# A change to a kernel

A Trainium2 kernel in raw Bass. Each change is traced through the code before it is run; then its result is given, and at the end why.

## The inputs

The reference program's inputs, by name, type and shape:

~~~text
x: float32 [4, 512, 512]
ctx_2048: float32 [4, 512, 512]
g_xattn: float32 [2]
g_ffn: float32 [2]
L0_xattn_Wi: float32 [1536, 16]
L0_xattn_bi: float32 [16]
L0_xattn_Wf: float32 [1536, 16]
L0_xattn_bf: float32 [16]
L0_xattn_ln_scale: float32 [512]
L0_ffn_gate_cp: float32 [8134]
L0_ffn_up_cp: float32 [8134]
L0_ffn_down_cp: float32 [8134]
L1_ffn_gate_w: float32 [2048, 512]
L1_ffn_up_w: float32 [2048, 512]
L1_ffn_down_w: float32 [512, 2048]
~~~

## The kernel

This version passes the check below. Parts that the changes do not touch are left out, as marked.

~~~python
from contextlib import ExitStack
import concourse.bass as bass
from concourse import mybir
import numpy as np
F32 = mybir.dt.float32
F16 = mybir.dt.float16
BF16 = mybir.dt.bfloat16
U32 = mybir.dt.uint32
U8 = mybir.dt.uint8
I32 = mybir.dt.int32
ALU = mybir.AluOpType
ACT = mybir.ActivationFunctionType
# ... lines 13 to 15 left out
P = 128
B, S, D = 4, 512, 512
NC = S // P
KD = D // P
TILES = B * NC
# ... lines 21 to 23 left out
INTER = 2048
KI = INTER // P
def scoped(nc, used):
    def sem(name):
        used.append(nc.alloc_semaphore(name))
        return used[-1]
# ... lines 30 to 32 left out
        self.eng, self.sem, self.it, self.per, self.n = eng, sem, it, per, 0
# ... lines 34 to 65 left out
    sem = scoped(nc, used)
# ... lines 67 to 84 left out
    ST = sb("ST", [P, NC, 6])
    MV = sb("MV", [P, B, NC, 2])
    SD = sb("SD", [P, B, NC])
    RS = sb("RS", [P, NC])
# ... lines 89 to 93 left out
    EPS = sb("EPS", [P, 3])
    T = [ps("T0")]
# ... lines 96 to 110 left out
    consts_in, tanh_ready, eps_ready = sem("a_consts_in"), sem("a_tanh"), sem("a_eps")
# ... lines 112 to 269 left out
            def spread(b):
                act.wait_ge(vr_ready, 2 * b + 2)
                nc.scalar.activation(VR[:, :], VR[:, :], ACT.Sqrt, scale=1.0 / DH, bias=EPS[:, 2:3]).then_inc(sv_ready, 1)
# ... lines 273 to 313 left out
            def transposes(b, first):
                for n in range(8 * b + first, 8 * b + first + 4):
                    src = xn_room[b % 2] if first == 0 else ctx_room[b]
                    if first:
                        pe.wait_ge(ctx_in[b], 16)
                    if n >= 6:
                        pe.wait_ge(t_taken, n - 5)
                    for c in range(NC):
                        if n % 8 == 0:
                            pe.wait_ge(xn_ready, b * NC + c + 1)
                        last = pe.transpose(ring[n % 6][:, c * P:(c + 1) * P], src[:, c, (n % 4) * P:(n % 4 + 1) * P], idf)
                    last.then_inc(t_ready, 1)
# ... lines 326 to 652 left out
RUNS = N_FLAT // P
RC = RUNS // P
SUB = 512
POLY = 4
# ... lines 657 to 664 left out
CLASSES = 8
PIECES = 5
# ... lines 667 to 671 left out
NF = N_RAW + MOMS
ROWS_C = INTER // CLASSES
def row_classes():
# ... lines 675 to 680 left out
    for c in range(CLASSES):
        rows = np.sort(by_knot[c * ROWS_C:(c + 1) * ROWS_C])
# ... lines 683 to 696 left out
CT_HIGH, CT_LOW, CT_AGAIN, CT_ROWS = 0, 32, 64, 64 + PIECES * POLY
def stacked(select):
    high = select.astype(np.float16)
    low = (select - high.astype(np.float64)).astype(np.float16)
    out = np.zeros((CT_ROWS, select.shape[1]), np.float16)
    for at, part in ((CT_HIGH, high), (CT_LOW, high), (CT_AGAIN, low)):
        out[at:at + PIECES * POLY] = part
    return out
def class_constants():
# ... lines 706 to 709 left out
    moments = np.zeros((D, CLASSES, 32))
    for c, (rows, knots, centre, regions, raw) in enumerate(row_classes()):
        at = slice(c * ROWS_C, (c + 1) * ROWS_C)
        phase = t[rows * D] - i[rows * D]
        for p in range(PIECES):
# ... lines 715 to 720 left out
            high = value[3].astype(np.float16).astype(np.float64)
# ... lines 722 to 732 left out
    moments = moments.reshape(KD, P, CLASSES * 32).transpose(1, 0, 2)
    index = ROW_ORDER.reshape(INTER // P, P).T
# ... lines 735 to 739 left out
def class_windows(cps):
    _, i = spline_grid()
    base = i.reshape(INTER, D)[ROW_ORDER, 0]
    at = np.clip(base[:, None] - 1 + np.arange(2 * POLY)[None, :], 0, N_CTRL - 1)
# ... lines 744 to 752 left out
def spline_constants():
    t, i = spline_grid()
    first = np.arange(RUNS) * P
# ... lines 756 to 769 left out
def windows(cp):
    _, i = spline_grid()
    base = i[np.arange(RUNS) * P][down_order()]
    at = np.clip(base[None, :] - 1 + np.arange(5)[:, None], 0, N_CTRL - 1)
    return np.ascontiguousarray(np.asarray(cp)[at].reshape(5, P, RC).transpose(1, 0, 2))
class SplineCoefficients:
    def __init__(self, nc, A, SCL, CO, scratch, stack):
        def sb(name, shape, dt=F32):
            return stack.enter_context(nc.sbuf_tensor(name, shape, dt))
        self.A, self.SCL, self.CO, self.scratch = A, SCL, CO, scratch
# ... lines 780 to 789 left out
        self.loaded, self.mx_ready, self.all_max, self.parts_ready, self.parts_stored, self.own = (
            nc.alloc_semaphore("k_" + n) for n in ("loaded", "mx", "all_max", "parts", "parts_stored", "own"))
    def load(self, sp):
        sp.dma_start(self.WIN[:, :, :], self.A["spline_windows"]).then_inc(self.loaded, 16)
        sp.dma_start(self.COEF[:, :, :, :],
                     self.A["spline_coefs"].rearrange("p (q m f) -> p q m f", q=2, m=4)).then_inc(self.loaded, 16)
        sp.dma_start(self.CPW[:, :, :, :], self.A["class_windows"]).then_inc(self.loaded, 16)
        sp.dma_start(self.CCOEF[:, :, :, :, :], self.A["class_coefs"].rearrange(
            "p (q n m k) -> p q n m k", q=PIECES, n=INTER // P, m=POLY)).then_inc(self.loaded, 16)
    def store(self, sp):
        sp.wait_ge(self.parts_ready, 3)
        for part in range(3):
# ... lines 802 to 807 left out
    def vector_steps(self, v):
        WIN, CPW, COEF, CCOEF, TMP, CF, CO, PB, MX, MXA, SC, SCL = (
# ... lines 810 to 814 left out
        v.wait_ge(self.loaded, 64)
# ... lines 816 to 819 left out
        for piece in range(2):
# ... lines 821 to 842 left out
        for t in range(2):
            step(v.tensor_scalar(CO[:, t, :, :], CO[:, t, :, :], SC[:, t:t + 1], None, ALU.mult))
# ... lines 845 to 849 left out
        step(v.tensor_tensor(CF[:, :, :, :], CF[:, :, :, :], PB[:, 0, :, :, :], ALU.subtract))
        v.tensor_copy(PB[:, 1, :, :, :], CF[:, :, :, :]).then_inc(parts_ready, 1)
        v.wait_ge(parts_ready, 2)
        yield
        step(v.tensor_tensor(CF[:, :, :, :], CF[:, :, :, :], PB[:, 1, :, :, :], ALU.subtract))
        v.tensor_copy(PB[:, 2, :, :, :], CF[:, :, :, :]).then_inc(parts_ready, 1)
CLASS_UNITS = 2 * INTER // SUB
# ... lines 857 to 868 stand in the diff
    sem = nc.alloc_semaphore
    NAT = sb("NAT", [P, KI, 2, D], F16)
    PW = sb("PW", [24, P])
    PWB = sb("PWB", [24, P], BF16)
    SEL = sb("SEL", [CT_ROWS, 2, CLASSES, NF], F16)
    CT = sb("CT", [CT_ROWS, 2, INTER], F16)
    MKC = sb("MKC", [NF, INTER // 4], I32)
    RH = W2[0:24, :, :, :].rearrange("p k a c -> p (k a c)").bitcast(BF16).rearrange("p (q a c) -> p q a c", q=RUNS // QW, a=2)
    MK = sb("MK", [P, RUNS // 4], I32)
    WF = sb("WF", [P, 4, SUB])
    ST = sb("STW", [P, TILES, 6])
    SD = sb("SDW", [P, TILES])
# ... lines 881 to 932 stand in the diff
            for u in range(UNITS_W):
                pool.wait_ge(wh_ready, u + 1)
                pool.tensor_tensor(weights(u, 1), WF[0:rows(u), u % 4, :], weights(u, 0), ALU.subtract).then_inc(wl_ready, 1)
        @block.scalar
        def _(act):
# ... lines 938 to 1073 stand in the diff
BLK = 32
QT = 1024
QTILES = D * INTER // (P * QT)
def rounded(v, own, src, val, mag, inv, nb):
    blocks = lambda a: a.rearrange("p (n k) -> p n k", k=BLK)
    wide = lambda a: a.unsqueeze(2).to_broadcast([P, nb, BLK])
    own.inc(v.tensor_tensor(blocks(val), blocks(src), wide(inv), ALU.mult))
    own.wait()
# ... lines 1082 to 1089 left out
    own.inc(v.tensor_tensor(val, val, mag, ALU.subtract))
# ... lines 1091 to 1105 left out
class WeightPeaks:
    def __init__(self, nc, A, AM, MXA, stack):
        self.raw, self.AM, self.MXA = A["ffn1_weights"], AM, MXA
        self.VAL = stack.enter_context(nc.sbuf_tensor("VALP", [P, 2, QT], F32))
        self.MX = stack.enter_context(nc.sbuf_tensor("MXQ", [P, 3], F32))
        self.raw_loaded = [nc.alloc_semaphore(f"p_raw{i}") for i in range(2)]
        self.peak_ready, self.mx_ready, self.all_max = (nc.alloc_semaphore("p_" + n) for n in ("peak", "mx", "all_max"))
# ... lines 1113 to 1129 left out
STEPS = KI
# ... lines 1131 to 1141 left out
    turned, last = [], -1
    for e in ended:
        last = max(e + 2, last + 1)
# ... lines 1145 to 1150 left out
class WeightQuantiser:
# ... lines 1152 to 1154 left out
    def place(self, nc, A, store, stack):
# ... lines 1156 to 1161 left out
        sem = nc.alloc_semaphore
# ... lines 1163 to 1167 left out
    def load(self, sp, n):
        if n >= Q_SLOTS:
            sp.wait_ge(self.ql_ready, n - Q_SLOTS + 1)
        sp.dma_start(self.VAL[:, n % Q_SLOTS, :], self.raw[n]).then_inc(self.raw_loaded[n % Q_SLOTS], 16)
# ... lines 1172 to 1177 left out
    def scales(self, v):
        n = [0]
        def step(ins):
            n[0] += 1
            ins.then_inc(self.scale_own, 1)
            v.wait_ge(self.scale_own, n[0])
        v.wait_ge(self.all_max, 1)
        step(v.tensor_scalar(self.MXA[:, :], self.MXA[:, :], 1e-30, None, ALU.max))
        step(v.tensor_scalar(self.SCQ[:, :].bitcast(U32), self.MXA[:, :].bitcast(U32), 0x7F800000, None, ALU.bitwise_and))
        step(v.reciprocal(self.SC[:, :], self.SCQ[:, :]))
        step(v.tensor_scalar(self.SC[:, :], self.SC[:, :], 8192.0, None, ALU.mult))
        step(v.tensor_scalar(self.AM[:, :, :], self.AM[:, :, :], 1.0 / 448.0, 1e-30, ALU.mult, ALU.max))
# ... lines 1190 to 1221 left out
    def low(self, pool, n):
        pool.wait_ge(self.qh_ready, n + 1)
        pool.tensor_tensor(self.Q[:, n % 2, 1, :], self.VAL[:, n % Q_SLOTS, :], self.Q[:, n % 2, 0, :],
                           ALU.subtract).then_inc(self.ql_ready, 1)
    def high(self, act, n):
        act.wait_ge(self.val_ready, n + 1)
        if n >= 2:
            act.wait_ge(self.stored[n % 2], 16 * (n // 2))
        self.nc.scalar.copy(self.Q[:, n % 2, 0, :], self.VAL[:, n % Q_SLOTS, :]).then_inc(self.qh_ready, 1)
    def turn(self, pe, n, banks, idh):
        pe.wait_ge(self.ql_ready, n + 1)
        for part in range(2):
            out = banks[part][:, :].bitcast(F16)
            for j in range(QT // P):
                at = j * P if n // QTILES < 2 else (j % KD) * 2 * P + (j // KD) * P
                last = pe.transpose(out[:, j * P:(j + 1) * P], self.Q[:, n % 2, part, at:at + P], idh)
            last.then_inc(self.tw_ready, 1)
    def turned(self, act, n, banks):
        for part in range(2):
            act.wait_ge(self.tw_ready, 2 * n + part + 1)
            self.nc.scalar.copy(self.Q[:, n % 2, part, :], banks[part][:, :].bitcast(F16)).then_inc(self.tw_taken, 1)
# ... lines 1243 to 1245 left out
class Features:
    def __init__(self, nc, A, X, MV, RS, idf, kept, stack):
        def sb(name, shape, dt=F32):
            return stack.enter_context(nc.sbuf_tensor(name, shape, dt))
        self.nc, self.A, self.X, self.MV, self.RS, self.idf, self.kept_at = nc, A, X, MV, RS, idf, kept
        self.XN = sb("XN0", [P, NC, D])
        self.XQ = sb("XQ0", [P, 2, KD, S], F16)
        self.MQ = sb("MQ0", [P, 2, 2, S], F16)
        self.CM = sb("CM0", [P, KD, CLASSES * 32], F16)
        self.F = [sb(f"F0{i}", [P, 2, CLASSES, S], F16) for i in range(2)]
        (self.cm_loaded, self.xq_kept, self.mq_kept, self.xn_ready, self.t_ready, self.xh_ready, self.xl_ready,
         self.m_ready, self.mh_ready, self.ml_ready) = (nc.alloc_semaphore("c_" + n) for n in (
             "cm", "xq_kept", "mq_kept", "xn", "t", "xh", "xl", "m", "mh", "ml"))
        self.f_loaded = [nc.alloc_semaphore(f"c_f{i}") for i in range(2)]
        self.taken = None
    def load(self, sp):
        sp.dma_start(self.CM[:, :, :], self.A["class_moments"].rearrange("p (k f) -> p k f", k=KD)).then_inc(self.cm_loaded, 16)
# ... lines 1263 to 1268 left out
    def keep_elements(self, sp, b):
        sp.wait_ge(self.xl_ready, b * KD + KD)
        sp.dma_start(self.kept_at[b % 2, 0:D].rearrange("(k p) a s -> p a k s", p=P), self.XQ[:, :, :, :]).then_inc(self.xq_kept, 16)
    def near_elements(self, sp, b):
        sp.wait_ge(self.xq_kept, 16 * (b + 1))
        for r in range(WINDOWS - 1):
            self.elements(sp, b, r)
    def keep_moments(self, sp, b):
        sp.wait_ge(self.ml_ready, b * 2 + 2)
        sp.dma_start(self.kept_at[b % 2, D:FEATURE_ROWS].rearrange("(m p) a s -> p m a s", p=P),
                     self.MQ[:, :, :, :]).then_inc(self.mq_kept, 16)
    def near_moments(self, sp, b):
        sp.wait_ge(self.mq_kept, 16 * (b + 1))
        self.elements(sp, b, WINDOWS - 1)
        sp.dma_start(self.F[b % 2][N_RAW:NF, :, :, :], self.kept_at[b % 2, D:FEATURE_ROWS].rearrange(
            "(c f) a s -> f a c s", f=32)[0:MOMS]).then_inc(self.f_loaded[b % 2], 16)
    def in_place(self, pe, b):
        pe.wait_ge(self.f_loaded[b % 2], 16 * (WINDOWS + 1) * (b // 2 + 1))
    def norm(self, v, b, cs):
        for c in cs:
            if b:
                v.wait_ge(self.t_ready, b * KD)
            n = b * NC + c
            v.tensor_scalar(self.XN[:, c, :], self.X[:, n, :], self.MV[:, n, 0:1], self.RS[:, n:n + 1],
                            ALU.subtract, ALU.mult).then_inc(self.xn_ready, 1)
    def high(self, act, b, ks, T):
        for k in ks:
            act.wait_ge(self.t_ready, b * KD + k + 1)
            self.nc.scalar.activation(self.XQ[:, 0, k, :], T[k % 2][:, :], ACT.Copy, scale=XS).then_inc(self.xh_ready, 1)
    def low(self, v, b, ks, T):
        for k in ks:
# ... lines 1300 to 1311 stand in the diff
    def t_free(self, pe):
# ... lines 1313 to 1335 stand in the diff
    sem = nc.alloc_semaphore
    F = features.F
    HL = sb("HL0", [P, KI, S], F16)
    HH = sb("HH0", [P, KI, S], F16)
    SG = sb("SG0", [P, 2, S])
    HM = sb("HM0", [P, 2, S])
    DS = sb("DS0", [P, 4])
    T, GU = ([stack.enter_context(nc.psum_tensor(f"F{n}{i}", [P, 512], F32)) for i in range(2)] for n in ("T", "G"))
    DN = [stack.enter_context(nc.psum_tensor(f"FD{i}", [P, 512], F32)) for i in range(NC)]
    w2_loaded = [sem(f"c_w2{i}") for i in range(2)]
    (g_ready, u_ready, sg_ready, hm_ready, hh_ready, hl_ready, dn_ready, x_added, ds_ready) = (sem("c_" + n) for n in (
        "g", "u", "sg", "hm", "hh", "hl", "dn", "x_added", "ds"))
    def pair(b, i):
        return ((GU, DN[0:2], DN[2:4])[i % 3]) if b == 0 else GU
    def stage_tiles(s):
        return range(sum(STAGE_TILES[0:s]), sum(STAGE_TILES[0:s + 1]))
    with nc.Block() as block:
        @block.sync
        def _(sp):
            sp.wait_ge(nat_stored, 16 * (KI // 4))
# ... lines 1356 to 1375 left out
        def _(pool):
            def step(b, i):
                pool.wait_ge(hh_ready, b * KI + i + 1)
                pool.tensor_tensor(HL[:, KI - 1 - i, :], HM[:, i % 2, :], HH[:, i, :], ALU.subtract).then_inc(hl_ready, 1)
            pool.wait_ge(idx_loaded, 16)
            pool.wait_ge(nat_stored, 16 * (KI // 4))
            for i in range(KI):
                pool.indirect_dma_start(W2[:, i, :, :].rearrange("p a c -> p (a c)"), None, natural,
                                        bass.IndirectOffsetOnAxis(ap=IDX[:, i:i + 1], axis=0)).then_inc(w2_loaded[2 * i // KI], 16)
            for s in range(STAGES):
                for i in range(STEPS):
                    at = s * STEPS + i
# ... lines 1388 to 1396 left out
        def _(act):
            def silu(b, i):
# ... lines 1399 to 1401 left out
                nc.scalar.activation(SG[:, i % 2, :], pair(b, i)[0][:, :], ACT.Silu, scale=DS[:, 0:1]).then_inc(sg_ready, 1)
            def high(b, i):
                act.wait_ge(hm_ready, b * KI + i + 1)
                nc.scalar.copy(HH[:, i, :], HM[:, i % 2, :]).then_inc(hh_ready, 1)
            act.wait_ge(ds_ready, 5)
            for i in range(KI):
                silu(0, i)
                if i:
                    high(0, i - 1)
            high(0, KI - 1)
            for s in range(STAGES):
                for i in range(STEPS):
                    at = s * STEPS + i
                    for n in range(Q_TILES):
                        if TURN_STEP[n] + 1 == at:
                            quantiser.turned(act, n, T)
                    if s + 2 < B:
                        if i == PREP_HOOKS[0] + 1:
                            features.high(act, s + 2, range(0, 2), T)
# ... lines 1421 to 1427 stand in the diff
                    if s + 1 < B:
                        silu(s + 1, i)
                        high(s + 1, i)
        @block.tensor
        def _(pe):
            def gate_up(b, i):
                c = i // (ROWS_C // P)
                banks, before = pair(b, i), 3 if b == 0 else 1
                rows, cols = slice(0, NF), slice(i * P, (i + 1) * P)
                if b or i >= before:
                    pe.wait_ge(sg_ready, b * KI + i - before + 1)
                for t in range(2):
                    if t == 1 and (b or i >= before):
                        pe.wait_ge(hm_ready, b * KI + i - before + 1)
                    for n, (lhs, rhs) in enumerate(((0, 0), (0, 1), (1, 0))):
                        last = pe.matmul(banks[t][:, :], GW[rows, t, lhs, cols], F[b % 2][rows, rhs, c, :],
# ... lines 1444 to 1455 left out
            for s in range(STAGES):
                for i in range(STEPS):
                    at = s * STEPS + i
# ... lines 1459 to 1469 left out
                    else:
                        c, part = divmod(i, 4)
                        if part == 0:
                            pe.wait_ge(x_added, (s - 1) * NC + c + 1)
                        for j in range(4 * part, 4 * part + 4):
                            if c == 0:
                                pe.wait_ge(hl_ready, s * KI + j + 1)
                            down(s, c, j)
                    if s + 2 < B:
                        if i == PREP_HOOKS[0]:
                            features.transposes(pe, s + 2, range(0, 2), T)
# ... lines 1481 to 1487 stand in the diff
                            quantiser.turn(pe, n, T, idh)
                            features.taken = quantiser.tw_taken, 2 * n + 2
        @block.vector
        def _(v):
            n_own = [0]
            def own(ins):
                n_own[0] += 1
                ins.then_inc(ds_ready, 1)
                v.wait_ge(ds_ready, n_own[0])
            def gated(b, i):
# ... lines 1498 to 1501 left out
                v.scalar_tensor_tensor(out=HM[:, i % 2, :], in0=pair(b, i)[1][:, :], scalar=DS[:, 1:2], in1=SG[:, i % 2, :],
                                       op0=ALU.mult, op1=ALU.mult).then_inc(hm_ready, 1)
            def low(i):
                v.wait_ge(hh_ready, i + 1)
                if i == KI // 2:
                    v.wait_ge(nat_stored, 16 * (KI // 4))
                v.tensor_tensor(HL[:, KI - 1 - i, :], HM[:, i % 2, :], HH[:, i, :], ALU.subtract).then_inc(hl_ready, 1)
# ... lines 1509 to 1518 left out
            chunks = quantiser.rounding(v)
            for i in range(KI):
                gated(0, i)
                if i:
                    low(i - 1)
            low(KI - 1)
            for s in range(STAGES):
                for i in range(STEPS):
                    at = s * STEPS + i
                    if s + 2 < B:
                        if i < 2:
                            features.norm(v, s + 2, range(2 * i, 2 * i + 2))
                        if i == PREP_HOOKS[0] + 1:
                            features.low(v, s + 2, range(0, 2), T)
# ... lines 1533 to 1539 stand in the diff
                        if i == STEPS - 1:
                            for c in range(NC):
                                add(s, c)
                        gated(s + 1, i)
                    elif i % 4 == 3:
                        add(s, i // 4)
AH, AC = 8, 64
# ... lines 1547 to 1555 left out
class Normaliser:
    def __init__(self, nc, X, stack, banks):
        def sb(name, shape, dt=F32):
            return stack.enter_context(nc.sbuf_tensor(name, shape, dt))
        self.X = X
# ... lines 1561 to 1567 left out
        (self.sum_ready, self.all_ready, self.r_ready, self.rep_taken, self.o_taken, self.x_added) = (
            nc.alloc_semaphore("d_" + n) for n in ("sum", "all", "r", "rep_taken", "o_taken", "x_added"))
    def spread(self, sp, g):
        sp.wait_ge(self.r_ready, g + 1)
        for q in range(2):
            if g:
                sp.wait_ge(self.rep_taken, 2 * g + q - 1)
            for par in range(2):
                row = 64 * q + 32 * par
                for at in range(AC * par, AC * (par + 1), 32):
                    sp.dma_start(self.RB[at:at + 32, q, :], self.R4[row:row + 32, :]).then_inc(self.rep_in[q], 16)
# ... lines 1579 to 1589 left out
    def inverse_sums(self, v, g):
# ... lines 1591 to 1594 left out
        v.reciprocal(self.R4[:, :], self.TB[:, :]).then_inc(self.r_ready, 1)
# ... lines 1596 to 1601 left out
class Tokens:
    def __init__(self, nc, X, idh, stack):
        def sb(name, shape, dt=F32):
            return stack.enter_context(nc.sbuf_tensor(name, shape, dt))
        self.nc, self.X, self.idh = nc, X, idh
        self.ROOM = sb("ROOM3", [P, NC, D])
        self.XN, self.XV, self.XM = (self.ROOM[:, i, :] for i in range(3))
        self.XQ = self.ROOM[:, 3, :].bitcast(F16).rearrange("p (a d) -> p a d", a=2)
# ... lines 1610 to 1614 left out
        self.ST = sb("ST3", [P, 6])
        self.MV = sb("MV3", [P, 2])
        self.SD = sb("SD3", [P, 1])
        self.EPS = sb("EPS3", [P, 1])
# ... lines 1619 to 1624 left out
    def high(self, act, tt):
        act.wait_ge(self.xv_ready, tt + 1)
        self.nc.scalar.copy(self.XQ[:, 0, :], self.XV).then_inc(self.xh_ready, 1)
# ... lines 1628 to 1633 left out
        for part in range(2):
# ... lines 1635 to 1637 left out
    def moments(self, v, tt):
        own = Tally(v, self.s_own, tt, S_OWN)
        own.inc(v.bn_stats(self.ST[:, :], self.X[:, ds(tt, 1), :]))
        own.wait()
        v.sem_inc(self.passed, 1)
        v.bn_aggr(self.MV[:, :], self.ST[:, :]).then_inc(self.mv_ready, 1)
        own.done()
    def prepare(self, v, tt):
        own = Tally(v, self.x_own, tt, X_OWN)
        XN, XV, XM, XA, XI, SD = self.XN, self.XV, self.XM, self.XA, self.XI, self.SD
# ... lines 1648 to 1669 left out
def attention_phase(nc, A, X, tg, idf, store, WH1, WL1, norm, tokens, stack):
    def sb(name, shape, dt=F32):
        return stack.enter_context(nc.sbuf_tensor(name, shape, dt))
    sem = nc.alloc_semaphore
# ... lines 1674 to 1680 left out
    ST = sb("ST2", [P, NC, 6])
    MV = sb("MV2", [P, NC, 2])
    SD = sb("SD2", [P, NC])
    RS = sb("RS2", [P, NC])
    NB = sb("NB2", [P, NC])
    EPS = tokens.EPS
    CM = sb("CM2", [P, B, 8])
# ... lines 1688 to 1706 left out
    half = [slice(0, AC), slice(AC, P)]
# ... lines 1708 to 1751 left out
            def low(b, cs):
                pool.wait_ge(qh_ready, b + 1)
                ins = pool.tensor_tensor(Q2[:, b % 2, 1, cs, :], XN[:, cs, :], Q2[:, b % 2, 0, cs, :], ALU.subtract)
                if cs.stop == NC:
                    ins.then_inc(ql_ready, 1)
# ... lines 1757 to 1813 left out
            def high(b, cs):
                act.wait_ge(xn_ready, b + 1)
                ins = nc.scalar.copy(Q2[:, b % 2, 0, cs, :], XN[:, cs, :])
                if cs.stop == NC:
                    ins.then_inc(qh_ready, 1)
# ... lines 1819 to 2019 left out
            def low(b, cs):
                v.wait_ge(cs_ready, b + 1)
                v.wait_ge(kh_ready, b + 1)
                ins = v.scalar_tensor_tensor(out=K2[:, b % 2, 1, cs, :], in0=CTX[b % 2][:, cs, :], scalar=CM[:, b, 4:5],
                                             in1=K2[:, b % 2, 0, cs, :], op0=ALU.mult, op1=ALU.subtract)
                if cs.stop == NC:
                    ins.then_inc(kl_ready, 1)
# ... lines 2027 to 2101 left out
    sem = nc.alloc_semaphore
# ... lines 2103 to 2116 left out
    T = [stack.enter_context(nc.psum_tensor(f"HT{i}", [P, 2, 4, P], F16)) for i in range(2)]
# ... lines 2118 to 2345 left out
        X = top.enter_context(nc.sbuf_tensor("X", [P, TILES, D], F32))
# ... lines 2347 to 2354 left out
        CO = top.enter_context(nc.sbuf_tensor("CO", [P, 2, INTER // P, PIECES * POLY], F32))
        store = nc.dram_tensor("quantised_weights", [Q_TILES, 2, P, QT], F16).ap()
        scratch = nc.dram_tensor("spline_scratch", [3, 2, 4, RUNS], BF16).ap()
        features_kept = nc.dram_tensor("features_kept", [2, FEATURE_ROWS, 2, S], F16).ap()
        natural = nc.dram_tensor("down_weights", [INTER, 2 * D], F16).ap()
# ... lines 2360 to 2373 left out
            nat_stored = nc.alloc_semaphore("nat_stored")
            IDX = weights.enter_context(nc.sbuf_tensor("IDX", [P, KI], I32))
            idx_loaded = nc.alloc_semaphore("idx_loaded")
# ... lines 2377 to 2412 left out
~~~

## The check

Each version is built for the chip and then run in the instruction-level simulator with its race detector on. The run must end, and the outputs must be finite and agree with the reference within bounds. A version can fail by a data race, a semaphore race, a deadlock, NaN or inf, wrong values, a read of memory that it has not written, or a refusal by the build. The simulator fills memory that was never written with NaN and refuses most reads of bytes that still belong to an earlier tile.

## Change 1, to the kernel above

~~~diff
--- before.py
+++ after.py
@@ -857,12 +857,15 @@
 DOWN_UNITS = RUNS // SUB
 UNITS_W = CLASS_UNITS + DOWN_UNITS
 QW = 2048
-MOMENT_UNIT = 3
-STATS_UNITS = (0, 1, 2, 4, 13, 15, 16, 17, 18, 19, 20, 21)
-SPREAD_UNIT = 5
-NORM_UNITS = (6, 7)
-SPLIT_UNITS = (9, 11)
-MOMENT_UNIT_1 = 14
+CHUNKS = 2 * INTER // SUB
+CHUNK_TURNS = (0, 1, 4, 7)
+TURNS = UNITS_W + CHUNKS // 2
+TURN_OF = [n for n in range(TURNS) if n not in CHUNK_TURNS]
+TURN_X = {4: (0, 0), 5: (0, 1), 6: (0, 2), 7: (0, 3), 16: (1, 0), 17: (1, 1), 18: (1, 2), 19: (1, 3)}
+MOMENT_X = {10: (0, 0, 0), 11: (0, 0, 1), 12: (0, 1, 0), 13: (0, 1, 1), 22: (1, 0, 0), 23: (1, 0, 1), 24: (1, 1, 0), 25: (1, 1, 1)}
+NORM_X = {1: ((0, 0), (0, 1)), 2: ((0, 2), (0, 3)), 12: ((1, 0),), 13: ((1, 1),), 14: ((1, 2),), 15: ((1, 3),)}
+STATS_X = {5: 4, 6: 5, 8: 6, 9: 7, 14: 8, 15: 9, 16: 10, 17: 11, 18: 12, 19: 13, 20: 14, 21: 15}
+SPREAD_X = {0: (0, NC), 11: (NC, 2 * NC), 23: (2 * NC, TILES)}
 def spline_phase(nc, A, X, CO, MV, RS, GW, W2, idf, scratch, natural, nat_stored, IDX, idx_loaded, features, quantiser, used, stack):
     def sb(name, shape, dt=F32):
         return stack.enter_context(nc.sbuf_tensor(name, shape, dt))
@@ -881,52 +884,56 @@
     EPS = sb("EPSW", [P, 1])
     PS = [stack.enter_context(nc.psum_tensor(f"SP{i}", [P, SUB], F32)) for i in range(6)]
     T = [stack.enter_context(nc.psum_tensor(f"ST{i}", [P, SUB], F32)) for i in range(2)]
-    loaded, pw_ready, rh_loaded = sem("b_loaded"), sem("b_pw"), sem("b_rh")
-    (ct_zero, ct_ready, ct_high, ct_rest, pp_ready, wf_copied, wf_selected, wh_ready, wl_ready, st_ready, mv_ready,
+    loaded, pw_loaded, pw_ready = sem("b_loaded"), sem("b_pw_loaded"), sem("b_pw")
+    rh_loaded = [sem(f"b_rh{q}") for q in range(RUNS // QW)]
+    (ct_zero, ct_high, ct_rest, filled, emptied, wf_copied, wf_selected, wh_ready, wl_ready, st_ready, mv_ready,
      sd_ready, eps_ready) = (sem("b_" + n) for n in (
-         "ct_zero", "ct", "ct_high", "ct_rest", "pp", "wf_copied", "wf_selected", "wh", "wl", "st", "mv", "sd", "eps"))
-    CHUNKS = 2 * INTER // SUB
+         "ct_zero", "ct_high", "ct_rest", "filled", "emptied", "wf_copied", "wf_selected", "wh", "wl", "st", "mv", "sd", "eps"))
     nc.clear_and_free_semaphores(used)
-    def chunk(j):
-        return PS[j % 6]
-    def unit(u):
-        return PS[2 * ((u + 1) % 3)], PS[2 * ((u + 1) % 3) + 1]
+    def banks(n):
+        return PS[2 * (n % 3)], PS[2 * (n % 3) + 1]
     def rows(u):
-        return NF if u < CLASS_UNITS else P
+        return P if u < DOWN_UNITS else NF
     def weights(u, part):
-        if u < CLASS_UNITS:
-            t, g = divmod(u, INTER // SUB)
-            return GW[0:NF, t, part, g * SUB:(g + 1) * SUB]
-        return NAT[:, u - CLASS_UNITS, part, :]
+        if u < DOWN_UNITS:
+            return NAT[:, u, part, :]
+        t, g = divmod(u - DOWN_UNITS, INTER // SUB)
+        return GW[0:NF, t, part, g * SUB:(g + 1) * SUB]
+    def chunk(n, half):
+        j = 2 * CHUNK_TURNS.index(n) + half
+        t, g = divmod(j, INTER // SUB)
+        return j, t, g
     with nc.Block() as block:
         @block.sync
         def _(sp):
-            sp.dma_start(SEL[:, :, :, :], A["class_select"].rearrange("r (a c f) -> r a c f", a=2, c=CLASSES)).then_inc(loaded, 16)
-            sp.dma_start(MKC[:, :], A["class_second"]).then_inc(loaded, 16)
-            sp.dma_start(PW[:, :], A["spline_powers"]).then_inc(loaded, 16)
-            features.load(sp)
+            sp.dma_start(PW[:, :], A["spline_powers"]).then_inc(pw_loaded, 16)
             for q in range(RUNS // QW):
                 cols = slice(q * QW, (q + 1) * QW)
                 for n, (part, _) in enumerate(PARTS):
                     sp.dma_start(RH[4 * n:4 * n + 4, q, :, :],
-                                 scratch[part, :, :, cols].rearrange("a m c -> m a c")).then_inc(rh_loaded, 16)
+                                 scratch[part, :, :, cols].rearrange("a m c -> m a c")).then_inc(rh_loaded[q], 16)
                 sp.dma_start(MK[:, q * QW // 4:(q + 1) * QW // 4],
-                             A["spline_second"][:, q * QW // 4:(q + 1) * QW // 4]).then_inc(rh_loaded, 16)
+                             A["spline_second"][:, q * QW // 4:(q + 1) * QW // 4]).then_inc(rh_loaded[q], 16)
+            features.load(sp)
+            sp.dma_start(SEL[:, :, :, :], A["class_select"].rearrange("r (a c f) -> r a c f", a=2, c=CLASSES)).then_inc(loaded, 16)
+            sp.dma_start(MKC[:, :], A["class_second"]).then_inc(loaded, 16)
+            sp.dma_start(IDX[:, :], A["class_rows"]).then_inc(idx_loaded, 16)
+            def keep_down(k):
+                sp.wait_ge(wl_ready, k + 4)
+                sp.dma_start(natural.rearrange("(k p) c -> p k c", p=P)[:, k:k + 4, :],
+                             NAT[:, k:k + 4, :, :].rearrange("p k a c -> p k (a c)")).then_inc(nat_stored, 16)
             features.keep_elements(sp, 0)
+            keep_down(0)
             features.near_elements(sp, 0)
+            keep_down(4)
             features.keep_moments(sp, 0)
             features.near_moments(sp, 0)
-            sp.dma_start(IDX[:, :], A["class_rows"]).then_inc(idx_loaded, 16)
-            for k in range(0, KI, 4):
-                sp.wait_ge(wl_ready, CLASS_UNITS + k + 4)
-                sp.dma_start(natural.rearrange("(k p) c -> p k c", p=P)[:, k:k + 4, :],
-                             NAT[:, k:k + 4, :, :].rearrange("p k a c -> p k (a c)")).then_inc(nat_stored, 16)
-                if k == 0:
-                    features.keep_elements(sp, 1)
-                    features.near_elements(sp, 1)
-                elif k == 4:
-                    features.keep_moments(sp, 1)
-                    features.near_moments(sp, 1)
+            keep_down(8)
+            keep_down(12)
+            features.keep_elements(sp, 1)
+            features.near_elements(sp, 1)
+            features.keep_moments(sp, 1)
+            features.near_moments(sp, 1)
         @block.gpsimd
         def _(pool):
             pool.memset(CT[:, :, :], 0.0).then_inc(ct_zero, 1)
@@ -938,136 +945,148 @@
             def high(u):
                 act.wait_ge(wf_selected, u + 1)
                 nc.scalar.copy(weights(u, 0), WF[0:rows(u), u % 4, :]).then_inc(wh_ready, 1)
+            u = 0
             act.wait_ge(eps_ready, 1)
-            act.wait_ge(mv_ready, NC)
-            nc.scalar.activation(SD[:, 0:NC], MV[:, 0:NC, 1], ACT.Sqrt, bias=EPS[:, 0:1]).then_inc(sd_ready, 1)
-            act.wait_ge(ct_zero, 1)
-            for j in range(CHUNKS):
-                act.wait_ge(ct_ready, j + 1)
-                t, g = divmod(j, INTER // SUB)
-                nc.scalar.copy(CT[CT_HIGH:CT_HIGH + PIECES * POLY, t, g * SUB:(g + 1) * SUB],
-                               chunk(j)[0:PIECES * POLY, :]).then_inc(ct_high, 1)
-            features.high(act, 0, range(0, KD), T)
-            for u in range(UNITS_W):
-                act.wait_ge(pp_ready, u + 1)
-                if u >= 4:
-                    act.wait_ge(wl_ready, u - 3)
-                nc.scalar.copy(WF[0:rows(u), u % 4, :], unit(u)[0][0:rows(u), :]).then_inc(wf_copied, 1)
-                if u:
-                    high(u - 1)
-                if u == MOMENT_UNIT:
-                    features.high_moments(act, 0, T)
-                if u == SPREAD_UNIT:
-                    act.wait_ge(mv_ready, 2 * NC)
-                    nc.scalar.activation(SD[:, NC:2 * NC], MV[:, NC:2 * NC, 1], ACT.Sqrt, bias=EPS[:, 0:1]).then_inc(sd_ready, 1)
-                if u in SPLIT_UNITS:
-                    half = SPLIT_UNITS.index(u)
-                    if half == 0:
+            for n in range(TURNS):
+                act.wait_ge(filled, n + 1)
+                if n in CHUNK_TURNS:
+                    act.wait_ge(ct_zero, 1)
+                    for half in range(2):
+                        j, t, g = chunk(n, half)
+                        nc.scalar.copy(CT[CT_HIGH:CT_HIGH + PIECES * POLY, t, g * SUB:(g + 1) * SUB],
+                                       banks(n)[half][0:PIECES * POLY, :]).then_inc(ct_high, 1)
+                else:
+                    if u >= 4:
+                        act.wait_ge(wl_ready, u - 3)
+                    nc.scalar.copy(WF[0:rows(u), u % 4, :], banks(n)[0][0:rows(u), :]).then_inc(wf_copied, 1)
+                    if u:
+                        high(u - 1)
+                    u += 1
+                if n in SPREAD_X:
+                    first, end = SPREAD_X[n]
+                    act.wait_ge(mv_ready, end)
+                    nc.scalar.activation(SD[:, first:end], MV[:, first:end, 1], ACT.Sqrt, bias=EPS[:, 0:1]).then_inc(sd_ready, 1)
+                if n in TURN_X:
+                    b, k = TURN_X[n]
+                    if b and k == 0:
                         act.wait_ge(features.xq_kept, 16)
-                    features.high(act, 1, range(2 * half, 2 * half + 2), T)
-                if u == MOMENT_UNIT_1:
-                    act.wait_ge(features.mq_kept, 16)
-                    features.high_moments(act, 1, T)
+                    features.high(act, b, [k], T)
+                if n in MOMENT_X:
+                    b, m, part = MOMENT_X[n]
+                    if part:
+                        if b and m == 0:
+                            act.wait_ge(features.mq_kept, 16)
+                        features.high_moments(act, b, [m], T)
             high(UNITS_W - 1)
-            act.wait_ge(mv_ready, TILES)
-            nc.scalar.activation(SD[:, 2 * NC:TILES], MV[:, 2 * NC:TILES, 1], ACT.Sqrt, bias=EPS[:, 0:1]).then_inc(sd_ready, 1)
         @block.tensor
         def _(pe):
-            for j in range(CHUNKS):
-                t, g = divmod(j, INTER // SUB)
-                if j >= 6:
-                    pe.wait_ge(ct_rest, 2 * (j - 5))
-                for n in range(SUB // P):
-                    last = pe.transpose(chunk(j)[0:PIECES * POLY, n * P:(n + 1) * P], CO[:, t, g * (SUB // P) + n, :], idf)
-                last.then_inc(ct_ready, 1)
-            features.transposes(pe, 0, range(0, 2), T)
-            features.transposes(pe, 0, range(2, 4), T)
-            pe.wait_ge(loaded, 16 * 3)
-            for u in range(UNITS_W):
-                banks = unit(u)
-                if u == MOMENT_UNIT - 1:
-                    pe.wait_ge(features.cm_loaded, 16)
-                    features.moments(pe, 0, T)
-                if u in SPLIT_UNITS:
-                    half = SPLIT_UNITS.index(u)
-                    features.transposes(pe, 1, range(2 * half, 2 * half + 2), T)
-                if u == MOMENT_UNIT_1:
-                    features.moments(pe, 1, T)
-                if u >= 3:
-                    pe.wait_ge(wf_selected, u - 2)
-                if u < CLASS_UNITS:
-                    t, g = divmod(u, INTER // SUB)
-                    pe.wait_ge(ct_rest, (8, 12, 16)[min(u, 2)])
+            u = 0
+            for n in range(TURNS):
+                if n in TURN_X:
+                    b, k = TURN_X[n]
+                    features.transposes(pe, b, [k], T)
+                if n in MOMENT_X:
+                    b, m, part = MOMENT_X[n]
+                    if b == m == part == 0:
+                        pe.wait_ge(features.cm_loaded, 16)
+                    features.moments(pe, b, m, range(2 * part, 2 * part + 2), T)
+                if n >= 3:
+                    chunks = sum(m <= n - 3 for m in CHUNK_TURNS)
+                    if n - 3 in CHUNK_TURNS:
+                        pe.wait_ge(emptied, chunks)
+                    else:
+                        pe.wait_ge(wf_selected, n - 2 - chunks)
+                pair = banks(n)
+                if n in CHUNK_TURNS:
+                    for half in range(2):
+                        j, t, g = chunk(n, half)
+                        for i in range(SUB // P):
+                            last = pe.transpose(pair[half][0:PIECES * POLY, i * P:(i + 1) * P], CO[:, t, g * (SUB // P) + i, :], idf)
+                    last.then_inc(filled, 1)
+                    continue
+                if u < DOWN_UNITS:
+                    q, i = divmod(u, QW // SUB)
+                    if u == 0:
+                        pe.wait_ge(pw_ready, 1)
+                    if i == 0:
+                        pe.wait_ge(rh_loaded[q], 16 * 7)
                     for piece in range(2):
-                        for n in range(SUB // ROWS_C):
-                            c = g * (SUB // ROWS_C) + n
-                            last = pe.matmul(banks[piece][0:NF, n * ROWS_C:(n + 1) * ROWS_C], SEL[:, piece, c, :],
+                        last = pe.matmul(pair[piece][:, :], PWB[:, :], RH[:, q, piece, i * SUB:(i + 1) * SUB],
+                                         start=True, stop=True)
+                else:
+                    t, g = divmod(u - DOWN_UNITS, INTER // SUB)
+                    if u == DOWN_UNITS:
+                        pe.wait_ge(loaded, 16 * 2)
+                        pe.wait_ge(ct_rest, 2 * CHUNKS)
+                    for piece in range(2):
+                        for i in range(SUB // ROWS_C):
+                            c = g * (SUB // ROWS_C) + i
+                            last = pe.matmul(pair[piece][0:NF, i * ROWS_C:(i + 1) * ROWS_C], SEL[:, piece, c, :],
                                              CT[:, t, c * ROWS_C:(c + 1) * ROWS_C], start=True, stop=True)
-                else:
-                    q, n = divmod(u - CLASS_UNITS, QW // SUB)
-                    if u == CLASS_UNITS:
-                        pe.wait_ge(pw_ready, 1)
-                        pe.wait_ge(rh_loaded, 16 * 7 * (RUNS // QW))
-                    for piece in range(2):
-                        last = pe.matmul(banks[piece][:, :], PWB[:, :], RH[:, q, piece, n * SUB:(n + 1) * SUB],
-                                         start=True, stop=True)
-                last.then_inc(pp_ready, 1)
+                last.then_inc(filled, 1)
+                u += 1
         @block.vector
         def _(v):
             v.memset(EPS[:, :], 1e-5).then_inc(eps_ready, 1)
+            n_eps = 1
+            def spread(m):
+                first, end = SPREAD_X[m]
+                v.wait_ge(st_ready, end)
+                for n in range(first, end):
+                    v.bn_aggr(MV[:, n, :], ST[:, n, :]).then_inc(mv_ready, 1)
             for n in range(NC):
                 v.bn_stats(ST[:, n, :], X[:, n, :]).then_inc(st_ready, 1)
-            v.wait_ge(st_ready, NC)
-            for n in range(NC):
-                v.bn_aggr(MV[:, n, :], ST[:, n, :]).then_inc(mv_ready, 1)
-            v.wait_ge(ct_zero, 1)
-            for j in range(CHUNKS):
-                if j == 6:
-                    features.low(v, 0, range(0, 2), T)
-                if j == 2:
-                    v.wait_ge(sd_ready, 1)
-                    v.reciprocal(RS[:, 0:NC], SD[:, 0:NC]).then_inc(eps_ready, 1)
-                    v.wait_ge(eps_ready, 2)
-                    features.norm(v, 0, range(NC))
-                v.wait_ge(ct_high, j + 1)
-                t, g = divmod(j, INTER // SUB)
-                n, cols = PIECES * POLY, slice(g * SUB, (g + 1) * SUB)
-                v.tensor_tensor(CT[CT_LOW:CT_LOW + n, t, cols], chunk(j)[0:n, :], CT[CT_HIGH:CT_HIGH + n, t, cols],
-                                ALU.subtract).then_inc(ct_rest, 1)
-                v.tensor_copy(CT[CT_AGAIN:CT_AGAIN + n, t, cols], CT[CT_HIGH:CT_HIGH + n, t, cols]).then_inc(ct_rest, 1)
-            features.low(v, 0, range(2, 4), T)
-            v.wait_ge(loaded, 16 * 3)
+            spread(0)
+            quantiser.scales(v)
+            v.wait_ge(pw_loaded, 16)
             v.tensor_copy(PWB[:, :], PW[:, :]).then_inc(pw_ready, 1)
-            for u in range(UNITS_W):
-                if u == CLASS_UNITS:
-                    v.wait_ge(rh_loaded, 16 * 7 * (RUNS // QW))
-                v.wait_ge(wf_copied, u + 1)
-                v.wait_ge(pp_ready, u + 1)
-                at = u % (INTER // SUB) if u < CLASS_UNITS else u - CLASS_UNITS
-                mask = (MKC if u < CLASS_UNITS else MK)[:, :].bitcast(U8)[:, at * SUB:(at + 1) * SUB]
-                v.copy_predicated(WF[0:rows(u), u % 4, :], mask, unit(u)[1][0:rows(u), :]).then_inc(wf_selected, 1)
-                if u == MOMENT_UNIT:
-                    features.low_moments(v, 0, T)
-                if u in STATS_UNITS:
-                    n = STATS_UNITS.index(u) + NC
-                    v.bn_stats(ST[:, n, :], X[:, n, :]).then_inc(st_ready, 1)
-                    if n in (2 * NC - 1, TILES - 1):
-                        v.wait_ge(st_ready, n + 1)
-                        for m in range(NC if n < 2 * NC else 2 * NC, n + 1):
-                            v.bn_aggr(MV[:, m, :], ST[:, m, :]).then_inc(mv_ready, 1)
-                if u in NORM_UNITS:
-                    half = NORM_UNITS.index(u)
-                    if half == 0:
-                        v.wait_ge(sd_ready, 2)
-                        v.reciprocal(RS[:, NC:2 * NC], SD[:, NC:2 * NC]).then_inc(eps_ready, 1)
-                        v.wait_ge(eps_ready, 3)
-                    features.norm(v, 1, range(2 * half, 2 * half + 2))
-                if u in SPLIT_UNITS:
-                    half = SPLIT_UNITS.index(u)
-                    features.low(v, 1, range(2 * half, 2 * half + 2), T)
-                if u == MOMENT_UNIT_1:
-                    features.low_moments(v, 1, T)
-            quantiser.scales(v)
+            u = 0
+            for n in range(TURNS):
+                pair = banks(n)
+                if n in CHUNK_TURNS:
+                    for half in range(2):
+                        j, t, g = chunk(n, half)
+                        size, cols = PIECES * POLY, slice(g * SUB, (g + 1) * SUB)
+                        v.wait_ge(ct_high, j + 1)
+                        ins = v.tensor_tensor(CT[CT_LOW:CT_LOW + size, t, cols], pair[half][0:size, :],
+                                              CT[CT_HIGH:CT_HIGH + size, t, cols], ALU.subtract)
+                        if half:
+                            ins.then_inc(emptied, 1)
+                        v.tensor_copy(CT[CT_AGAIN:CT_AGAIN + size, t, cols], CT[CT_HIGH:CT_HIGH + size, t, cols]).then_inc(ct_rest, 2)
+                else:
+                    v.wait_ge(wf_copied, u + 1)
+                    if u < DOWN_UNITS:
+                        q, i = divmod(u, QW // SUB)
+                        if i == 0:
+                            v.wait_ge(rh_loaded[q], 16 * 7)
+                        mask = MK[:, :].bitcast(U8)[:, u * SUB:(u + 1) * SUB]
+                    else:
+                        if u == DOWN_UNITS:
+                            v.wait_ge(loaded, 16 * 2)
+                        at = (u - DOWN_UNITS) % (INTER // SUB)
+                        mask = MKC[:, :].bitcast(U8)[:, at * SUB:(at + 1) * SUB]
+                    v.copy_predicated(WF[0:rows(u), u % 4, :], mask, pair[1][0:rows(u), :]).then_inc(wf_selected, 1)
+                    u += 1
+                if n in SPREAD_X and n:
+                    spread(n)
+                if n in NORM_X:
+                    if n - 1 in SPREAD_X:
+                        first, end = SPREAD_X[n - 1]
+                        v.wait_ge(sd_ready, n_eps)
+                        v.reciprocal(RS[:, first:end], SD[:, first:end]).then_inc(eps_ready, 1)
+                        n_eps += 1
+                        v.wait_ge(eps_ready, n_eps)
+                    for b, c in NORM_X[n]:
+                        features.norm(v, b, [c])
+                if n in TURN_X:
+                    b, k = TURN_X[n]
+                    features.low(v, b, [k], T)
+                if n in MOMENT_X:
+                    b, m, part = MOMENT_X[n]
+                    if part:
+                        features.low_moments(v, b, [m], T)
+                if n in STATS_X:
+                    v.bn_stats(ST[:, STATS_X[n], :], X[:, STATS_X[n], :]).then_inc(st_ready, 1)
             v.wait_ge(sd_ready, 3)
             v.reciprocal(RS[:, 2 * NC:TILES], SD[:, 2 * NC:TILES]).then_inc(eps_ready, 1)
             v.wait_ge(eps_ready, 4)
@@ -1300,12 +1319,12 @@
             v.wait_ge(self.xh_ready, b * KD + k + 1)
             v.scalar_tensor_tensor(out=self.XQ[:, 1, k, :], in0=T[k % 2][:, :], scalar=XS, in1=self.XQ[:, 0, k, :],
                                    op0=ALU.mult, op1=ALU.subtract).then_inc(self.xl_ready, 1)
-    def high_moments(self, act, b, T):
-        for m in range(2):
+    def high_moments(self, act, b, ms, T):
+        for m in ms:
             act.wait_ge(self.m_ready, b * 2 + m + 1)
             self.nc.scalar.activation(self.MQ[:, m, 0, :], T[m][:, :], ACT.Copy, scale=MS).then_inc(self.mh_ready, 1)
-    def low_moments(self, v, b, T):
-        for m in range(2):
+    def low_moments(self, v, b, ms, T):
+        for m in ms:
             v.wait_ge(self.mh_ready, b * 2 + m + 1)
             v.scalar_tensor_tensor(out=self.MQ[:, m, 1, :], in0=T[m][:, :], scalar=MS, in1=self.MQ[:, m, 0, :],
                                    op0=ALU.mult, op1=ALU.subtract).then_inc(self.ml_ready, 1)
@@ -1313,23 +1332,30 @@
         if self.taken:
             pe.wait_ge(*self.taken)
     def transposes(self, pe, b, ks, T):
-        self.t_free(pe)
         pe.wait_ge(self.xn_ready, b * NC + NC)
+        alone = len(ks) == 1
+        if not alone or ks[0] < 2:
+            self.t_free(pe)
+        else:
+            pe.wait_ge(self.xl_ready, b * KD + ks[0] - 1)
         for k in ks:
             for c in range(NC):
                 last = pe.transpose(T[k % 2][:, c * P:(c + 1) * P], self.XN[:, c, k * P:(k + 1) * P], self.idf)
             last.then_inc(self.t_ready, 1)
-        self.taken = self.xl_ready, b * KD + ks[-1] + 1
-    def moments(self, pe, b, T):
-        self.t_free(pe)
-        self.taken = self.ml_ready, b * 2 + 2
-        pe.wait_ge(self.xl_ready, b * KD + KD)
-        for m in range(2):
-            for k in range(KD):
-                for part in range(2):
-                    last = pe.matmul(T[m][:, :], self.CM[:, k, m * P:(m + 1) * P], self.XQ[:, part, k, :],
-                                     start=(k == 0 and part == 0), stop=(k == KD - 1 and part == 1))
+        if not alone or k == KD - 1:
+            self.taken = self.xl_ready, b * KD + k + 1
+    def moments(self, pe, b, m, ks, T):
+        if m == ks[0] == 0:
+            self.t_free(pe)
+            pe.wait_ge(self.xl_ready, b * KD + KD)
+        for k in ks:
+            for part in range(2):
+                last = pe.matmul(T[m][:, :], self.CM[:, k, m * P:(m + 1) * P], self.XQ[:, part, k, :],
+                                 start=(k == 0 and part == 0), stop=(k == KD - 1 and part == 1))
+        if k == KD - 1:
             last.then_inc(self.m_ready, 1)
+            if m:
+                self.taken = self.ml_ready, b * 2 + 2
 def ffn0_phase(nc, A, X, tg, idh, GW, W2, natural, nat_stored, IDX, idx_loaded, features, SCL, quantiser, stack):
     def sb(name, shape, dt=F32):
         return stack.enter_context(nc.sbuf_tensor(name, shape, dt))
@@ -1421,7 +1447,7 @@
                         if i == PREP_HOOKS[1] + 1:
                             features.high(act, s + 2, range(2, 4), T)
                         if i == PREP_HOOKS[2] + 1:
-                            features.high_moments(act, s + 2, T)
+                            features.high_moments(act, s + 2, range(2), T)
                     for n in range(Q_TILES):
                         if ROUNDED_STEP[n] + 1 == at:
                             quantiser.high(act, n)
@@ -1481,7 +1507,8 @@
                         if i == PREP_HOOKS[1]:
                             features.transposes(pe, s + 2, range(2, 4), T)
                         if i == PREP_HOOKS[2]:
-                            features.moments(pe, s + 2, T)
+                            for m in range(2):
+                                features.moments(pe, s + 2, m, range(KD), T)
                     for n in range(Q_TILES):
                         if TURN_STEP[n] == at:
                             features.t_free(pe)
@@ -1533,7 +1560,7 @@
                         if i == PREP_HOOKS[1] + 1:
                             features.low(v, s + 2, range(2, 4), T)
                         if i == PREP_HOOKS[2] + 1:
-                            features.low_moments(v, s + 2, T)
+                            features.low_moments(v, s + 2, range(2), T)
                     for n in range(CHUNK_STEP.count(at)):
                         next(chunks)
                     if s + 1 < B:
~~~

### Trace

1. Hunks in order.
   - The constants become turn tables (`CHUNK_TURNS`, `TURN_X`, `MOMENT_X`, `NORM_X`, `STATS_X`, `SPREAD_X`).
   - The setup hunk alters semaphores `pw_loaded`, `rh_loaded[q]`, `filled` and `emptied`, the PS pairing `banks(n)`, and the unit order: NAT (down) first, GW (class) later. It also reorders the sync DMAs.
   - The scalar, tensor and vector streams become one loop over turns, touching PS, T, WF, CT, SD, MV, RS, XN, XQ and MQ. `quantiser.scales` moves forward.
   - `high_moments`, `low_moments`, `transposes` and `moments` take ranges. Three ffn0 call sites follow them.

2. Sizes. RUNS = 8192, DOWN_UNITS = 16, CLASS_UNITS = 8, UNITS_W = 24, CHUNKS = 8, TURNS = 28. Four chunk turns leave 24 unit turns. Unit 0 is turn 2, unit 1 turn 3, unit 2 turn 5, unit 3 turn 6, unit 4 turn 8, and from there u = n - 4. Class unit 16 is turn 20 and unit 23 is turn 27. `chunk` gives j = 0,1 / 2,3 / 4,5 / 6,7, with t = 0 for j below 4. All eight blocks of CT are covered.

3. Can the tensor engine overwrite a PS pair too early?
   - Turn 3 reuses turn 0's pair: chunks = 1, wait `emptied` 1.
   - Turn 5 reuses turn 2: chunks = 2, wait `wf_selected` 5-2-2 = 1, which is unit 0.
   - Turn 10 reuses turn 7: `emptied` 4. Turn 27 reuses turn 24: wait 27-2-4 = 21, unit 20.
   - `emptied` rises on the second half's subtract. The first half's subtract precedes it on the strict FIFO queue, and each subtract waits `ct_high, j + 1`, so the scalar reads are finished too. The counts agree.

4. Do scalar and vector meet in a bank? In unit turns scalar reads pair[0] and vector reads pair[1]. In chunk turns vector reads a half only after scalar's copy of that half, while scalar may be on the other half, another bank. Vector no longer waits `pp_ready`. `wf_copied` u+1 comes from a scalar copy that itself waited `filled, n + 1`, and `filled` sits on the last matmul of both pieces. PE completes in order, so the order carries over.

5. CT. Vector dropped its own `ct_zero` wait. Scalar waits `ct_zero` before the first `ct_high`, and vector waits `ct_high`. `ct_rest` now rises by 2 on each CT_AGAIN copy: 8 × 2 = 16 = `2 * CHUNKS`, awaited at unit 16. The CT_LOW subtracts precede those copies on the vector queue, so nothing reads CT unfinished.

6. Is `.then_inc(ct_rest, 2)` legal on a compute instruction? The Trainium skill's top page says compute semaphores increment by 1. No other printed compute instruction uses a larger amount. Whether the builder checks this is not shown. The count itself is right, so this stays a possible build refusal.

7. Down inputs. PW has its own semaphore (16). PWB is copied before the vector loop, and turn 2 on PE waits `pw_ready`. Each `rh_loaded[q]` gets six parts (24 rows / 4) plus MK: 7 × 16. PE and vector both wait for the full sum at i == 0, so no partial count is used. The MK slice for u = 15 ends at byte 8192, the tile's end. `loaded` now has two DMAs, and 32 is awaited by both readers of SEL and MKC.

8. WF ring. Unit 4 waits `wl_ready` 1. That needs `high(0)`, issued by scalar at unit 1. Unit 23 waits 20, which needs `high(19)`, issued at unit 20. No cycle.

9. Statistics. Before the loop four bn_stats and `spread(0)` give `mv_ready` 4. Scalar's square root at turn 0 follows. Vector at turn 1 waits `sd_ready` 1, raises `eps_ready` to 2 and waits for it. Stats 4 to 7 are issued at turns 5, 6, 8 and 9, then `spread(11)` waits 8. Turn 12 waits `sd_ready` 2 and eps 3. Stats 8 to 15 end at turn 21, and `spread(23)` waits 16. Scalar gives `wf_copied` for turns 11 and 23 before waiting for `mv_ready`, so vector reaches the spread. The closing waits of 3 and 4 match.

10. T banks, batch 0. Turn 4 needs `xn_ready` 4, reached at vector turn 2. k = 0 and 1 use T[0] and T[1]. k = 2 (turn 6) waits `xl_ready` 1, and k = 3 waits 2: the last reader of the same bank each time, since low follows `xh_ready`. `taken` becomes xl 4. Moments at turn 10 wait for 4. Turn 11 adds k = 2,3 without start, finishing T[0]. Turns 12 and 13 do T[1]; other matmuls between them go to PS banks, so their first_mm clears leave T's bits alone. `taken` is then ml 2.

11. Batch 1. norm at turn 12 waits `t_ready` 4, so XN is free, and `xn_ready` reaches 8 at turn 15. Turns 16 and 17 go through t_free (ml 2), turns 18 and 19 wait xl 5 and 6. XQ is rewritten by scalar after `xq_kept` 16 and `t_ready` 5, which follows the batch-0 moments on PE. MQ is rewritten at turn 23 after `mq_kept` 16. The `m == ks[0] == 0` test is true once per batch, in ffn0 too.

12. Can sync block this? Its waits run xl 4, wl 4, xq_kept 16, wl 8 (turn 11 or 12), ml 2 (turn 13), mq_kept 16, wl 12, wl 16, xl 8, xq_kept 32, ml 4, mq_kept 32. Scalar's turn 16 needs only the first, and turn 23 only `keep_moments(0)`. The second keep cannot raise those counters before scalar's waits, because it needs the later xl and ml. No ambiguity.

13. `quantiser.scales` before the loop waits `all_max` 1. The pool stream of this block holds only the memset and the unit loop, so that increment must come from earlier code, left out here. Its buffers' placement is unseen. The old call was in the same block, so the names exist.

14. What is unfinished at the block's end? Before, pool's last writes went to NAT and sync waited for them. Now units 20 to 23 write GW with no later `wl_ready` wait, and ffn0's matmuls read GW. The printed ffn0 ends with `add(s, i // 4)` on X, likewise awaited by no printed line in its block, so compute results crossing a block rest on its closing barrier. NAT stores now start earlier, and `nat_stored` still totals 64.

15. Remaining helpers in ffn0. `range(2)` restores both moments. With two-element ks, `transposes` uses t_free and sets `taken` to the last k + 1, as before.

16. Weighing. Bank reuse, counters and order all close. The riskiest new access is PE writing T[0] for k = 2 while k = 0 may still be read, closed by `pe.wait_ge(self.xl_ready, b * KD + ks[0] - 1)`. The residual risks are the increment of 2 and the GW tail at the block boundary, neither shown to fail. The forecast is a pass.

Verdict before the run: it passes the check (chance of passing: 80 in 100).

### Result

The version passed the check. It also gave the right result on a Trainium2 chip.

## Why change 1 passed

A near version failed with a data race:

~~~text
PsumBankConflict: PSUM bank conflict (core 0): PE WRITE(FT0) and the earlier Activation READ(FT0) both use PSUM bank 0, partitions 0-31, and nothing orders them: the earlier instruction is Activation instruction #563 and engine PE is only synchronized with Activation instructions through #561.
Prior Instruction I-4479 : ACT TensorCopy wait:S[q_tw]>=15 out=[dt.float16@QQ_set+2048:[[4096, 128], [1, 1024]]] in=[dt.float16@FT0_set:[[1024, 128], [1, 1024]]]  update:S[q_tw_taken]++1
[cut]
~~~

From that version to this one:

~~~diff
--- before.py
+++ after.py
@@ -1346,5 +1346,7 @@
             self.taken = self.xl_ready, b * KD + k + 1
     def moments(self, pe, b, m, ks, T):
-        pe.wait_ge(self.xl_ready, b * KD + KD)
+        if m == ks[0] == 0:
+            self.t_free(pe)
+            pe.wait_ge(self.xl_ready, b * KD + KD)
         for k in ks:
             for part in range(2):
@@ -1353,5 +1355,6 @@
         if k == KD - 1:
             last.then_inc(self.m_ready, 1)
-            self.taken = self.ml_ready, b * 2 + m + 1
+            if m:
+                self.taken = self.ml_ready, b * 2 + 2
 def ffn0_phase(nc, A, X, tg, idh, GW, W2, natural, nat_stored, IDX, idx_loaded, features, SCL, quantiser, stack):
     def sb(name, shape, dt=F32):
~~~

The break is outside the rewritten `spline_phase`. `moments` is also called in ffn0, where `features.transposes`, `quantiser.turn` and `features.moments` share T (FT0, FT1) on PE. After a turn, `features.taken = quantiser.tw_taken, 2 * n + 2` records that scalar's copies must end first. The passing version keeps `self.t_free(pe)` before the m = 0 matmuls, and ks = `range(KD)` there makes `m == ks[0] == 0` true.

The near version dropped that call and kept only the `xl_ready` wait. Those values come from vector's split of the batch's transposes and say nothing about a later turn. Its message names a scalar read of FT0 waiting `S[q_tw]>=15`. From `2 * n + part + 1`, that is n = 7, part 0, so the recorded wait would be `tw_taken` 16. PE was synchronized only through #561, the read is #563. The PE write is likely the first moment matmul; the message does not name it.

The rule, from the Trainium skill's PSUM page and the message alike: two engines on one bank and quadrant need an order between them. The other differing lines move `taken` to m = 1; with no `t_free` between the two m, the final value `b * 2 + 2` is the same, so likely inert. The simulator run and the chip run both passed.

The trace in hindsight. The forecast was right, but the trace did not close the place that broke the near version. Step 11 notes that the test holds once per batch, "in ffn0 too"; step 15 checks only the ranges and `transposes`. No step sets `moments` against `quantiser.turned` and `tw_taken`, so "Bank reuse, counters and order all close" in step 16 claimed more than was traced. The recounted numbers hold: turn and unit map, ring waits, 7 × 16, `ct_rest` 16, xl 5 and 6. The result settles step 6 (the build accepts an increment of 2) and gives no fault at step 14's block boundary. Step 13 rested on left-out lines, and step 14 on a presumed closing barrier.

To carry over. When a helper that uses shared PSUM banks is split and its waits moved under a condition, check at every call site, in other phases too, that the last reader of those banks, here `quantiser.turned`, is still awaited before the first matmul.
